# A change to a kernel

A Trainium2 kernel in raw Bass. Each change is traced through the code before it is run; then its result is given, and at the end why.

## The inputs

From the reference program:

~~~python
kernel_name = 'mk_decoder_preln_d2_seqx_r2_93de48'
~~~

The reference program's inputs, by name, type and shape:

~~~text
x: float32 [2, 2048, 512]
ctx_1024: float32 [2, 77, 512]
mask_BxSxS2_ff1: float32 [2, 2048, 77]
L0_attn_Wq: float32 [512, 512]
L0_attn_bq: float32 [512]
L0_attn_Wk: float32 [512, 512]
L0_attn_bk: float32 [512]
L0_attn_Wv: float32 [512, 512]
L0_attn_bv: float32 [512]
L0_xattn_Wq: float32 [512, 512]
L0_xattn_bq: float32 [512]
L0_xattn_Wk: float32 [512, 512]
L0_xattn_bk: float32 [512]
L0_xattn_Wv: float32 [512, 512]
L0_xattn_bv: float32 [512]
L0_ffn_qweights: int32 [6, 512, 512]
L0_ffn_scales: float32 [6, 512, 32]
L0_ffn_biases: float32 [6, 512]
L0_ffn_lora_a: float32 [6, 32, 512]
L0_ffn_lora_b: float32 [6, 512, 32]
L0_ffn_ln_gamma: float32 [3, 512]
L0_ffn_ln_beta: float32 [3, 512]
L1_attn_Wq: float32 [512, 512]
L1_attn_bq: float32 [512]
L1_attn_Wk: float32 [512, 512]
L1_attn_bk: float32 [512]
L1_attn_Wv: float32 [512, 512]
L1_attn_bv: float32 [512]
L1_attn_k_kernel: float32 [512, 1024]
L1_attn_k_D: float32 [512]
L1_attn_ssm_kernel: float32 [512, 1024]
L1_attn_D: float32 [512]
L1_attn_Wo: float32 [512, 512]
L1_attn_bo: float32 [512]
L1_xattn_Wq: float32 [512, 512]
L1_xattn_Wk: float32 [512, 512]
L1_xattn_Wv: float32 [512, 512]
L1_xattn_Wo: float32 [512, 512]
L1_ffn_gate_kernel: float32 [512, 64]
L1_ffn_w0: float32 [64, 512, 1024]
L1_ffn_w1: float32 [64, 512, 1024]
L1_ffn_wo: float32 [64, 1024, 512]
~~~

## The kernel

This version passes the check below. Parts that the changes do not touch are left out, as marked.

~~~python
import numpy as np
import concourse.bass as bass
from concourse import mybir
from contextlib import ExitStack
F32 = mybir.dt.float32
I32 = mybir.dt.int32
U32 = mybir.dt.uint32
ALU = mybir.AluOpType
ACT = mybir.ActivationFunctionType
AX = mybir.AxisListType
P = 128
B, S, D = 2, 2048, 512
N = B * S
# ... lines 14 to 23 left out
    def __init__(self, st, name, per, unit=1, lead=1):
        self.sem = st.sem(name)
        self.per, self.unit, self.lead = per, unit, lead
# ... lines 27 to 41 left out
    def sb(self, name, shape, dt=F32):
        return self.ctx.enter_context(self.nc.sbuf_tensor(f"{self.name}_{name}", shape, dt, side=self.side))
# ... lines 44 to 50 left out
    def count(self, name, per, unit=1, lead=1):
# ... lines 52 to 71 left out
def over_whole(eng, n, first, main):
    first()
# ... lines 74 to 83 left out
class Front:
    def __init__(self, st, ps, bank, src, x=None, xn=None, xT=None, norm=True, x_in=None):
        self.st, self.src, self.norm = st, src, norm
# ... lines 87 to 89 left out
        self.bank, self.ps = bank, ps
# ... lines 91 to 147 left out
    def turn(self, pe, c, p, ident, nb=2):
# ... lines 149 to 156 left out
        bank = self.ps[:, self.bank + j % nb, :]
# ... lines 158 to 164 left out
    def keep_tile(self, act, c, p, j, nb=2):
        act.wait_ge(*self.tp_done(c, j + 1))
        act.activation(self.xT[:, p, :, j * P:(j + 1) * P],
                       self.ps[:, self.bank + j % nb, :].rearrange("p (k t) -> p k t", k=KD),
                       ACT.Copy).then_inc(self.xT_done.sem, 1)
def stage_attention(nc, x_in, x_out, ident_d, tri_d, wqT, wkT, wv, bq, bk, bv):
    NJ = S // P
    with Stage(nc, "at") as st:
        ps = st.banks()
# ... lines 174 to 245 left out
        after = lambda b, g, it: b * NW + WIDE.index((g, it)) + 1
        def wide_after(j):
            if j < 4:
                return range(4 * j, 4 * j + 4)
            mine = [n for n, (g, _) in enumerate(WIDE) if g == j // 4 - 1]
# ... lines 251 to 267 left out
        def _(sp):
# ... lines 269 to 285 left out
            sp.dma_start(bqT[:, :], bq.rearrange("(k p) -> p k", p=P), allow_slow_non_contiguous=True).then_inc(consts_in, 16)
# ... lines 287 to 420 left out
        def _(act):
            def keep(c):
                for j in range(TJ):
                    act.wait_ge(x_mm, part(c, j))
                    t = (c % CB) * TJ + j
                    act.activation(xT[:, :, t * P:(t + 1) * P], ps[:, j % 2, :].rearrange("p (k t) -> p k t", k=KD), ACT.Copy).then_inc(xT_done, 1)
# ... lines 427 to 434 left out
            for m in range(KD):
                act.wait_ge(m_mm, m + 1)
                act.activation(m_w[:, m, :], ps[:, 4 + m, :], ACT.Copy).then_inc(m_set, 1)
# ... lines 438 to 459 left out
        def _(pe):
            def turn(c):
# ... lines 462 to 510 left out
            turn(0)
            pe.wait_ge(m_set, KD)
            pe.wait_ge(u_set, 3)
            for b in range(B):
                for ci in range(1, CB):
                    turn(b * CB + ci)
# ... lines 517 to 536 left out
                if b + 1 < B:
                    turn((b + 1) * CB)
                for n in wide_after(NJ):
                    wide(b, n)
def pick(t, b):
# ... lines 542 to 546 left out
    return v.rearrange(f"p o {' '.join(rest)} -> p (o {rest[0]}) {' '.join(rest[1:])}")
# ... lines 548 to 554 left out
def open_cross(nc, tag, side, x_in, ident_d, ctxT_d, wq, wk, wv, bq=None, bk=None, bv=None, edge=False):
    st = Stage(nc, tag, side)
    st.y = st.sb("y", [P, 2, TJ, D]) if edge else None
    st.tail = st.sem("tail")
    st.ident = st.sb("ident", [P, P])
    st.ctxT = st.sb("ctxT", [P, KD, B * SK])
    st.wk = st.sb("wk", [P, KD, D])
    st.wv = st.sb("wv", [P, KD, D])
    st.wq = st.sb("wq", [P, KD, D])
    st.x = st.sb("x", [P, XR, TJ, D])
    st.bias = st.sb("bias", [P, 3, KD])
    st.bvB = st.sb("bvB", [SK, D])
    st.ident_in = st.sem("ident_in")
    st.c_ld = st.sem("c_ld")
    st.k_ld = [st.sem(f"k_ld{k}") for k in range(KD)]
    st.v_ld = st.sem("v_ld")
    st.b_ld = st.sem("b_ld")
    st.q_in = st.sem("q_in")
    st.x_ld = [st.sem(f"x_ld{r}") for r in range(XR)]
    def early(sp):
# ... lines 575 to 580 left out
        if bq is not None:
            sp.dma_start(st.bias[:, 1, :], bk.rearrange("(k p) -> p k", p=P), allow_slow_non_contiguous=True).then_inc(st.b_ld, 16)
            sp.dma_start(st.bvB[:, :], bv.rearrange("(o n) -> o n", o=1).to_broadcast([SK, D])).then_inc(st.b_ld, 16)
            sp.dma_start(st.bias[:, 0, :], bq.rearrange("(k p) -> p k", p=P), allow_slow_non_contiguous=True).then_inc(st.b_ld, 16)
        sp.dma_start(st.wq[:, :, :], weight_view(wq)).then_inc(st.q_in, 16)
    st.early = early
    return st
def stage_cross(nc, st, ahead, nxt, x_in, x_out, mask_d, biased=False, wo=None, xn_out=None):
    HB = H // 2
    U = 2 * TJ
    G = NC * U
# ... lines 592 to 595 left out
    scale = 1.0 / float(np.sqrt(HD))
# ... lines 597 to 599 left out
    with st:
        ps = st.banks()
# ... lines 602 to 641 left out
        v_set = st.sem("v_set")
# ... lines 643 to 682 left out
        for g in range(-U, END):
# ... lines 684 to 687 left out
            for c in range(NC):
                for t in range(TJ):
                    if turn_step(c, t) == g:
                        side.append(("turn", c * TJ + t))
# ... lines 692 to 698 left out
        def freed(events, n):
# ... lines 700 to 702 left out
            return {"turn": xT_done, "q": q_done, "out": y_done}[kind], i + 1
        side_at = {e: n for n, e in enumerate(side)}
        wide_at = {e: n for n, e in enumerate(wide)}
# ... lines 706 to 804 left out
        def _(dve):
# ... lines 806 to 892 left out
            for b in range(B):
                dve.wait_ge(kv_mm, KD + b + 1)
                if biased:
                    dve.wait_ge(b_ld, 48)
                    dve.tensor_tensor(v_s[:, b], ps[0:SK, 6 + b, :], bvB[:, :], ALU.add).then_inc(v_set, 1)
                else:
                    dve.tensor_copy(v_s[:, b], ps[0:SK, 6 + b, :]).then_inc(v_set, 1)
# ... lines 900 to 937 left out
        def _(act):
            def keep(c, t):
# ... lines 940 to 942 left out
                act.activation(xT[:, c % 2, :, t * P:(t + 1) * P], ps[:, 5, :].rearrange("p (k t) -> p k t", k=KD), ACT.Copy).then_inc(xT_done, 1)
            def keep_q(c, m):
# ... lines 945 to 950 left out
                else:
                    i = act.activation(qT[:, c % 2, m, :], bank, ACT.Copy, scale=scale)
                i.then_inc(q_done, 1)
            def keep_row(T):
# ... lines 955 to 957 left out
                act.activation(rxT[:, T % 4].rearrange("p k t -> p (k t)"), ps[:, 5, :], ACT.Copy).then_inc(nxt.xT_done, 1)
            def keep_logits(k):
# ... lines 960 to 963 left out
                act.activation(nxt.lg[:, c % 2, t:t + 2, :].rearrange("p t e -> p (t e)"), ps[:, 5, 0:2 * NE], ACT.Copy).then_inc(nxt.lg_done, 1)
            def keep_ranks(c):
# ... lines 966 to 968 left out
                act.activation(rk[:, :], ps[:, 5, 0:(TJ + 1) * NE], ACT.Copy).then_inc(rank_kept, 1)
# ... lines 970 to 972 left out
            for m in range(KD):
                act.wait_ge(kv_mm, m + 1)
                for h in range(4):
                    q = slice(h * HD, (h + 1) * HD)
# ... lines 977 to 980 left out
                    else:
                        i = act.activation(dst, src, ACT.Copy)
                i.then_inc(k_set, 1)
            if biased:
                act.activation(bias[:, 2, :], bias[:, 0, :], ACT.Copy, scale=scale).then_inc(bias_set, 1)
# ... lines 986 to 990 left out
            for g in range(END if onward else G + LV):
                v = g - LV
                if 0 <= v < G:
# ... lines 994 to 997 left out
                    act.activation(oT[:, T % 2, 2 * half:2 * half + 2, :].rearrange("p k t -> p (k t)"), ps[:, 4, 0:2 * P], ACT.Copy).then_inc(o_done, 1)
                v = g - LT
                if 0 <= v < G:
# ... lines 1001 to 1003 left out
                    act.activation(pT[:, v % 2].rearrange("s (b h) t -> s b h t", b=2),
                                   ps[0:SK, 2:4, :].rearrange("s b (h t) -> s b h t", h=4), ACT.Copy).then_inc(pT_done, 1)
# ... lines 1006 to 1026 left out
        def _(pe):
            def turn(c, t):
                n = side_at["turn", c * TJ + t]
# ... lines 1030 to 1044 left out
            def score(g):
# ... lines 1046 to 1053 left out
                for mm in range(2):
                    m = 2 * half + mm
                    for o in range(2):
                        rows = slice(o * P // 2, (o + 1) * P // 2)
                        i = pe.matmul(ps[:, o, mm * 2 * SK:(mm + 1) * 2 * SK], qT[rows, c % 2, m, j * P:(j + 1) * P], kblk[rows, c // CB, m, :],
# ... lines 1059 to 1125 left out
            for t in range(TJ):
                turn(0, t)
            pe.wait_ge(q_in, 16)
            pe.wait_ge(v_set, B)
# ... lines 1130 to 1135 left out
            for g in range(END if onward else G + LO + 1):
# ... lines 1137 to 1146 left out
                for c in range(1, NC):
                    for t in range(TJ):
                        if turn_step(c, t) == g:
                            turn(c, t)
# ... lines 1151 to 1160 left out
def open_ffn(nc, side, x_in, ident_d, qw, scT, la, lbT):
    R = la.shape[1]
    st = Stage(nc, "ff", side)
    st.R = R
    st.ident = st.sb("ident", [P, P])
    st.tail = st.sem("tail")
    st.x = st.sb("x", [P, 2, TJ, D])
    st.qi = st.sb("qi", [P, KD, D], I32)
    st.sc = st.sb("sc", [P, KD, D])
    st.la = st.sb("la", [KD * R, 2, P])
    st.lb = st.sb("lb", [KD * R, 2, D])
    st.ident_in = st.sem("ident_in")
    st.x_in = [st.sem("x_in0"), st.sem("x_in1")]
    st.q_in = st.sem("q_in")
    st.lora_in = st.sem("lora_in")
    def load_w(sp, b, i):
# ... lines 1177 to 1180 left out
        if i == 0:
            for k in range(KD):
                rows = slice(k * R, (k + 1) * R)
                sp.dma_start(st.la[rows], la[2 * b:2 * b + 2, :, k * P:(k + 1) * P].rearrange("i r d -> r i d")).then_inc(st.lora_in, 16)
                sp.dma_start(st.lb[rows], lbT[2 * b:2 * b + 2].rearrange("i r d -> r i d")).then_inc(st.lora_in, 16)
# ... lines 1186 to 1189 left out
    st.load_w, st.early = load_w, early
    return st
def stage_ffn(nc, st, nxt, x_in, x_out, bias, gamma, beta):
# ... lines 1193 to 1198 left out
    with st:
        ps = st.banks()
# ... lines 1201 to 1264 left out
        unit_at = {u: g for g, u in enumerate(units)}
# ... lines 1266 to 1272 left out
        for n, (b, i, k) in enumerate(QUARTERS):
# ... lines 1274 to 1296 left out
        def rows(s, u=None):
            c = s % NC
            return slice(c * CH, (c + 1) * CH) if u is None else slice(c * CH + u * P, c * CH + (u + 1) * P)
        lora_bank = lambda n: n if n < KD else side_bank(("l", n))
        lo, hi = slice(0, HW), slice(HW, D)
# ... lines 1302 to 1366 left out
        def _(pool):
# ... lines 1368 to 1391 left out
            def mix_rows(s, tb):
# ... lines 1393 to 1400 left out
                a11, a12 = hT[:, 0:HK, rows(s, tb)], hT[:, HK:KD, rows(s, tb)]
                a21, a22 = hT[:, 0:HK, rows(s, tb + 2)], hT[:, HK:KD, rows(s, tb + 2)]
# ... lines 1403 to 1454 left out
        def _(dve):
# ... lines 1456 to 1564 left out
            def places(g):
# ... lines 1566 to 1568 left out
                first = rows(s).start
                return [hT[:, tb + 2 * r, first + h * HW:first + (h + 1) * HW] for r in range(2) for h in range(2)]
# ... lines 1571 to 1638 left out
        def _(act):
# ... lines 1640 to 1653 left out
            def keep(c, j):
                act.wait_ge(x_mm, part(c, j))
                act.activation(hT[:, :, rows(c, j)], ps[:, side_bank(("x", c, j)), :].rearrange("p (k t) -> p k t", k=KD), ACT.Copy).then_inc(hT_set, 1)
# ... lines 1657 to 1689 left out
        def _(pe):
# ... lines 1691 to 1694 left out
            def turn(c, j):
# ... lines 1696 to 1706 left out
            def lora(n):
                b, i, k = QUARTERS[n]
                span = slice(k * st.R, (k + 1) * st.R)
# ... lines 1710 to 1713 left out
            def product(bank, lhs, rhs, first):
                for k in range(HK):
                    i = pe.matmul(bank[:, 0:HW], lhs[:, k], rhs[:, k], start=first and k == 0, stop=k == HK - 1, skip_group_check=not first)
                return i
            def operands(g):
                kind, s, tb = units[g]
                v = w[:, s // NC % 2, kind]
                mine, next_ = slice(tb * P, (tb + 1) * P), slice(HW + tb * P, HW + (tb + 1) * P)
                if kind == FIRST:
                    h = lambda k, u: hT[:, k:k + HK, rows(s, u)]
# ... lines 1724 to 1755 left out
            def side_work(g, slot):
                kind, s, tb = units[g]
                if kind == FIRST:
# ... lines 1759 to 1764 left out
                    if slot == 2 - tb and s == 0:
                        for j in (2 * tb, 2 * tb + 1):
                            turn(1, j)
# ... lines 1768 to 1770 left out
                else:
                    if slot == 1 - tb and s + 2 < NC:
                        for j in (2 * tb, 2 * tb + 1):
                            turn(s + 2, j)
# ... lines 1775 to 1829 left out
            def whole(g):
# ... lines 1831 to 1836 left out
                for i in range(2):
# ... lines 1838 to 1842 left out
                    for k in range(KD):
                        o = pe.matmul(bank[:, k * P:(k + 1) * P], hT[:, k, rows(s, u)], ident[:, :], start=False, stop=k == KD - 1)
# ... lines 1845 to 1853 left out
            for j in range(TJ):
                turn(0, j)
# ... lines 1856 to 1864 left out
    st = Stage(nc, tag, side)
    st.tail = st.sem("tail")
    st.ident = st.sb("ident", [P, P])
    st.x0 = st.sb("x0", [P, TJ, D])
    st.ident_in = st.sem("ident_in")
    st.x_in = [st.sem("x_in0"), st.sem("x_in1")]
# ... lines 1871 to 1873 left out
    st.early = early
    return st
def stage_project(nc, st, nxt, x_in, outs, ws, biases):
# ... lines 1877 to 1884 left out
    with st:
        ps = st.banks()
# ... lines 1887 to 1905 left out
        low = lambda n: slice(n * NPC, (n + 1) * NPC)
        high = lambda n: slice(NH + n * NPC, NH + (n + 1) * NPC)
# ... lines 1908 to 2052 left out
        def _(pe):
# ... lines 2054 to 2056 left out
            def product(bank, lhs, rhs, first):
                for k in range(HK):
                    i = pe.matmul(bank[:, 0:NPC], lhs[:, k], rhs[:, k], start=first and k == 0, stop=k == HK - 1, skip_group_check=not first)
                return i
            def rows(c, tb, right, lower):
# ... lines 2062 to 2065 left out
            def p4(g):
# ... lines 2067 to 2070 left out
                product(ps[:, g % 2], rows(c, tb, 1, 1), t_s[:, T4, :, low(n)], False).then_inc(p4_mm, 1)
            f.turn(pe, 0, 0, ident)
            pe.wait_ge(wl_in, 32)
            for g in range(W):
# ... lines 2075 to 2081 left out
                product(a, rows(c, tb, 0, 0), wl[:, 0:HK, low(n)], True).then_inc(p1_mm, 1)
# ... lines 2083 to 2086 left out
                product(b, rows(c, tb, 1, 0), wl[:, HK:, low(n)], True).then_inc(p2_mm, 1)
# ... lines 2088 to 2092 left out
                if g >= 2:
                    pe.wait_ge(c12_done, g - 1)
                pe.wait_ge(s_done, 4 * c + 1)
                product(e, mixed(c, tb, S1), t_s[:, T1, :, low(n)], True).then_inc(p5_mm, 1)
                if u == UC - 1 and c + 1 < NC:
                    f.turn_tile(pe, c + 1, 1 - c % 2, 2, ident)
                if g == 0:
                    pe.wait_ge(t_done, 2)
                pe.wait_ge(c11_set, g + 1)
                pe.wait_ge(s_done, 4 * c + 2)
                product(a, mixed(c, tb, S2), t_s[:, T2, :, low(n)], False).then_inc(p6_mm, 1)
                if u == UC - 1 and c + 1 < NC:
                    f.turn_tile(pe, c + 1, 1 - c % 2, 3, ident)
                pe.wait_ge(c22_set, g + 1)
                pe.wait_ge(s_done, 4 * c + 3)
                product(e, mixed(c, tb, S4), wh[:, HK:, low(n)], False).then_inc(p3_mm, 1)
                if g == 0:
                    pe.wait_ge(t_done, 3)
                pe.wait_ge(c12_set, g + 1)
# ... lines 2112 to 2119 stand in the diff
    t = np.arange(RT)
    lo = P // RES
# ... lines 2122 to 2143 stand in the diff
    return v.rearrange("(p i) (h d) -> p i h d", i=UN, d=CW)[:, :, hh, :]
# ... lines 2145 to 2152 stand in the diff
    st.gain_in = st.sem("gain_in")
    st.tab_in = [st.sem(n) for n in ("split_in", "fwd_in", "inv_in", "join_in")]
    st.x_in = [st.sem("x_in0"), st.sem("x_in1")]
    def early(sp):
        sp.dma_start(st.xin[:, 0], half_rows(kkT, 0)).then_inc(st.x_in[0], 16)
        for i, v in enumerate((kd, dd)):
            sp.dma_start(st.gain[:, :, i, :], v.rearrange("(o h d) -> o h d", o=1, h=D // CW)).then_inc(st.gain_in, 16)
# ... lines 2160 to 2166 stand in the diff
def stage_conv(nc, st, k_in, v_in, kv_d, y_out, kkT, ssT):
    NH = D // CW
    steps = []
    for hh in range(NH):
        for conv in range(2):
            steps.append((hh, conv, None, None))
            steps += [(hh, conv, b, s) for b in range(B) for s in range(2)]
    NST = len(steps)
    is_seg = [b is not None for _, _, b, _ in steps]
    seg_of = [sum(is_seg[:n]) for n in range(NST)]
    hat_of = [n - seg_of[n] for n in range(NST)]
    step_of = [n for n in range(NST) if is_seg[n]]
    split, fwd, inv, join, gain, xin = st.split, st.fwd, st.inv, st.join, st.gain, st.xin
    gain_in, x_in = st.gain_in, st.x_in
    with st:
        ps = st.banks()
# ... lines 2183 to 2189 stand in the diff
        y = st.sb("y", [P, 2, 2, 512])
        v1 = st.sb("v1", [P, 2, 4, CW])
        vt = st.sb("vt", [P, 2, 2, UN, CW])
        v_in_s = [st.sem(f"v_in{p}") for p in range(3)]
        stored = [st.sem(f"stored{p}") for p in range(3)]
        tapped = st.sem("tapped")
        aux_mm = st.sem("aux_mm")
        aux_act = st.sem("aux_act")
        aux_dve = st.sem("aux_dve")
        gt_in = [[st.sem(f"gt_in{p}{q}") for q in range(2)] for p in range(2)]
        z_mm = st.sem("z_mm")
        hat_set = st.sem("hat_set")
        z0_set = st.sem("z0_set")
        zp_done = st.sem("zp_done")
        m_done = st.sem("m_done")
        y_done = st.sem("y_done")
        v_mm = st.sem("v_mm")
        v_set = st.sem("v_set")
        vt_in = [[st.sem(f"vt_in{p}{q}") for q in range(4)] for p in range(2)]
        block = st.ctx.enter_context(nc.Block())
        units = [("split", 0, u) for u in range(8)]
        slot_units = {}
        for n in range(NST + 1):
            for q in range(4):
                mine = []
                if q < 2 and n + 1 < NST:
                    mine = [("split", n + 1, 4 * q + u) for u in range(4)]
                if q >= 2 and n and is_seg[n - 1]:
                    mine = [("join", n - 1, 2 * (q - 2) + u) for u in range(2)]
                slot_units[n, q] = range(len(units), len(units) + len(mine))
                units += mine
        unit_at = {u: a for a, u in enumerate(units)}
        by_dve = [kind == "join" and steps[n][1] == 0 for kind, n, _ in units]
        def taken(a):
            sem = aux_dve if by_dve[a] else aux_act
            return sem, sum(1 for e in by_dve[:a + 1] if e == by_dve[a])
        def group(n, q):
            return 4 * n + q + 1
        def seg_group(n, q):
            return 4 * seg_of[n] + q + 1
        def hat_group(n, q):
            return 4 * hat_of[n] + q + 1
        def zero_group(n, q):
            return 4 * sum(1 for i in range(n) if steps[i][3] == 0) + q + 1
        def one_group(n, q):
            return 4 * sum(1 for i in range(n) if steps[i][3] == 1) + q + 1
        def z_free(n, q):
            if not is_seg[n]:
                return [(hat_set, 2 * hat_group(n, q))]
# ... lines 2239 to 2245 stand in the diff
        def seg_rows(t, n):
            hh, _, b, s = steps[n]
            first = b * S + s * (S // 2)
            return half_rows(t[first:first + S // 2, :], hh)
        @block.sync
        def _(sp):
            def load_x(n):
                hh, conv, b, s = steps[n]
                if n >= 2:
                    sp.wait_ge(aux_mm, unit_at["split", n - 2, 7] + 1)
                    st.plain(sp)
                if b is None:
                    src = half_rows((kkT, ssT)[conv], hh)
                elif conv == 0:
                    src = seg_rows(k_in, n)
                else:
                    e = seg_of[n] - 4
                    sp.wait_ge(stored[e % 3], 16 * (e // 3 + 1))
                    st.plain(sp)
                    src = seg_rows(kv_d, n)
                sp.dma_start(xin[:, n % 2], src).then_inc(x_in[n % 2], 16)
            def load_v(n):
                e = seg_of[n]
                if e >= 3:
                    sp.wait_ge(stored[e % 3], 16 * (e // 3))
                    st.plain(sp)
                sp.dma_start(vb[:, e % 3], seg_rows(v_in, n)).then_inc(v_in_s[e % 3], 16)
            def spread(n, q):
                if n >= 2:
                    sp.wait_ge(z_mm, group(n - 2, 2 * q + 1))
                    st.plain(sp)
                sp.wait_ge(*taken(unit_at["split", n, 4 * q + 3]))
                st.plain(sp)
                for r in range(8):
                    sp.dma_start(gt[:, n % 2, 8 * q + r, :], g1[16 * r:16 * r + 16, q]).then_inc(gt_in[n % 2][q], 16)
            def gather(n, q):
                e = seg_of[n]
# ... lines 2283 to 2289 stand in the diff
                    sp.dma_start(vt[16 * r:16 * r + 16, e % 2, q // 2], v1[:, q % 2, a, :]).then_inc(vt_in[e % 2][q], 16)
            def store(n):
                e = seg_of[n]
                sp.wait_ge(*taken(unit_at["join", n, 3]))
                st.plain(sp)
                dst = kv_d if steps[n][1] == 0 else y_out
                sp.dma_start(seg_rows(dst, n), vb[:, e % 3]).then_inc(stored[e % 3], 16)
            spread(0, 0)
            spread(0, 1)
            for n in range(NST + 1):
                for q in range(4):
                    if slot_back(n, q):
                        gather(*slot_back(n, q))
                    if q == 0 and n < NST and is_seg[n] and steps[n][1] == 0:
                        load_v(n)
                    if q == 0 and n + 2 < NST and n == 0:
                        load_x(2)
                    if q == 2 and n + 3 < NST:
# ... lines 2308 to 2316 left out
        def _(act):
            def take(a):
# ... lines 2319 to 2323 left out
                if kind == "split":
                    if n and u % 4 == 0:
                        prior = n - 1
                        act.wait_ge(gt_in[prior % 2][u // 4], 128 * (prior // 2 + 1))
                    act.activation(g1[:, u // 4, 2 * (u % 4):2 * (u % 4) + 2, :].rearrange("p i d -> p (i d)"), bank, ACT.Copy).then_inc(aux_act, 1)
                else:
                    e = seg_of[n]
                    if e >= 3 and u == 0:
                        act.wait_ge(stored[e % 3], 16 * (e // 3))
                    act.activation(vb[:, e % 3, 2 * u:2 * u + 2, :].rearrange("p i d -> p (i d)"), bank, ACT.Copy).then_inc(aux_act, 1)
            for a in range(8):
                take(a)
            for n in range(NST + 1):
                for q in range(4):
                    if n < NST:
                        hh, conv, b, s = steps[n]
                        if not is_seg[n]:
                            act.wait_ge(z_mm, group(n, q))
# ... lines 2342 to 2355 stand in the diff
                        act.wait_ge(v_mm, h + 1)
# ... lines 2357 to 2364 stand in the diff
        def _(dve):
            def tap(n):
                hh, conv, _, _ = steps[n]
                dve.wait_ge(x_in[n % 2], 16 * (n // 2 + 1))
                dve.tensor_tensor(xin[0:1, n % 2, 0, :], xin[0:1, n % 2, 0, :], gain[0:1, hh, conv, :], ALU.add).then_inc(tapped, 1)
            def point(n, q):
# ... lines 2371 to 2378 stand in the diff
                else:
                    dve.wait_ge(z_mm, group(n, q))
# ... lines 2381 to 2388 stand in the diff
                if g > 1:
                    dve.wait_ge(y_done, 2 * (g - 1))
                for i, (z, h) in enumerate(((zr, 0), (zi, 1), (zr, 1), (zi, 0))):
                    dve.tensor_tensor(m[:, i, :], z, hat[:, q, h, :], ALU.mult).then_inc(m_done, 1)
                if g > 2:
                    dve.wait_ge(v_mm, g - 2)
                dve.wait_ge(m_done, 4 * (g - 1) + 2)
                dve.tensor_tensor(y[:, g % 2, 0, :], m[:, 0, :], m[:, 1, :], ALU.subtract).then_inc(y_done, 1)
                dve.wait_ge(m_done, 4 * g)
                dve.tensor_tensor(y[:, g % 2, 1, :], m[:, 2, :], m[:, 3, :], ALU.add).then_inc(y_done, 1)
            def take(a):
                if not by_dve[a]:
                    return
                _, n, u = units[a]
                e = seg_of[n]
                dve.wait_ge(aux_mm, a + 1)
                if u == 0:
                    dve.wait_ge(v_in_s[e % 3], 16 * sum(1 for i in range(e % 3, e + 1, 3) if steps[step_of[i]][1] == 0))
# ... lines 2407 to 2410 left out
            for n in range(NST + 1):
                for q in range(4):
# ... lines 2413 to 2416 left out
                    for a in slot_units[n, q]:
                        take(a)
        @block.tensor
        def _(pe):
            def aux(a):
                kind, n, u = units[a]
                if a >= 2:
                    pe.wait_ge(*taken(a - 2))
                bank = ps[:, a % 2, :]
                if kind == "split":
                    if u == 0:
                        if is_seg[n]:
                            pe.wait_ge(x_in[n % 2], 16 * (n // 2 + 1))
                        else:
                            pe.wait_ge(tapped, hat_of[n] + 1)
                    rows = xin[:, n % 2, 2 * (u % 4):2 * (u % 4) + 2, :].rearrange("p i d -> p (i d)")
                    i = pe.matmul(bank, split[:, u // 4, :], rows, start=True, stop=True)
                else:
                    e = seg_of[n]
                    if u == 0:
                        for q in range(4):
                            pe.wait_ge(vt_in[e % 2][q], 64 * (e // 2 + 1))
                    for q in range(2):
                        rows = vt[:, e % 2, q, 2 * u:2 * u + 2, :].rearrange("p i d -> p (i d)")
                        i = pe.matmul(bank, join[:, q, :], rows, start=q == 0, stop=q == 1)
                i.then_inc(aux_mm, 1)
# ... lines 2443 to 2469 stand in the diff
                aux(a)
            for i in range(1, 4):
                pe.wait_ge(st.tab_in[i], 16)
            spectrum(0, 0)
            for n in range(NST + 1):
# ... lines 2475 to 2485 stand in the diff
        out = st.sb("out", [P, 2, TJ, D])
        ident = st.sb("ident", [P, P])
        w = st.sb("w", [P, KD, D])
        bias = st.sb("bias", [P, D])
        qb = st.sb("q", [P, 2, TJ, D])
        xr = st.sb("xr", [P, 2, TJ, D])
        xb = st.sb("xb", [P, 2, TJ, D])
        f = Front(st, ps, 6, y_in)
        ident_in = st.sem("ident_in")
        w_in = st.sem("w_in")
        bias_in = st.sem("bias_in")
        first_in = [st.sem(f"first_in{j}") for j in range(TJ)]
        q_ld = [st.sem("q_ld0"), st.sem("q_ld1")]
        x_ld = [st.sem("x_ld0"), st.sem("x_ld1")]
        xb_done = st.count("xb_done", 1)
        o_mm = st.count("o_mm", TJ)
        o_done = st.count("o_done", TJ)
        stored = [st.sem("stored0"), st.sem("stored1")]
# ... lines 2504 to 2507 left out
        def _(sp):
            sp.dma_start(ident[:, :], ident_d).then_inc(ident_in, 16)
            def ahead(c, p):
                f.load(sp, c, p)
                sp.dma_start(qb[:, p], chunk_rows(q_in, c)).then_inc(q_ld[p], 16)
                rows(c, p)
            def rows(c, p):
# ... lines 2515 to 2517 left out
            def first():
# ... lines 2519 to 2523 left out
                rows(0, 0)
# ... lines 2525 to 2542 left out
            over_whole(sp, NC, first, main)
# ... lines 2544 to 2555 left out
        def _(dve):
# ... lines 2557 to 2567 left out
            def first():
# ... lines 2569 to 2579 left out
            over_whole(dve, NC, first, main)
# ... lines 2581 to 2591 left out
        def _(pe):
# ... lines 2593 to 2604 left out
            def first():
                turn_idle(pe, ps[:, 0], ident, 24)
                f.turn(pe, 0, 0, ident)
                pe.wait_ge(w_in, 16)
            over_whole(pe, NC, first, main)
NE, FF = 64, 1024
NTL = N // P
G = 64
# ... lines 2613 to 2622 left out
SPAN = DUMP + P
NBUF = 2
RND = float(2 ** 23)
def open_route(nc, tag, side, table, ident_d, gate, consts):
# ... lines 2627 to 2629 left out
    st = Stage(nc, tag, side)
    st.tail = st.sem("tail")
    st.ident = st.sb("ident", [P, P])
    st.gate = st.sb("gate", [P, KD, NE])
    st.before = st.sb("before", [P, P])
    st.iota = st.sb("iota", [P, NE])
    st.region = st.sb("region", [P, NE])
    st.step_buf = st.sb("step_buf", [P, NE])
    st.ranks = st.sb("ranks", [P, NE])
    st.places = st.sb("places", [P, NE])
    st.tiles = st.sb("tiles", [HALF, NG])
    st.token = st.sb("token", [P, NTL])
    st.ones = st.sb("ones", [P, P])
    st.lg = st.sb("lg", [P, 2, TJ, NE])
    st.work = st.sb("work", E3)
    st.at = st.sb("at", [P, NE])
    st.tw = st.sb("tw", [P, 2, NTL, 2])
    st.slot = st.sb("slot", [P, 2, NTL], U32)
    oh = st.sb("oh", [P, 2, 2] + E3[1:])
    both = st.sb("both", [P, 2, TJ + 1, NE])
# ... lines 2650 to 2656 left out
    st.consts_in = st.sem("consts_in")
    st.table_clear = st.sem("table_clear")
    st.one_set = st.sem("one_set")
    st.t_mm = st.sem("t_mm")
    st.xT_done = st.sem("xT_done")
    st.l_mm = st.sem("l_mm")
    st.lg_done = st.sem("lg_done")
    st.picked = st.sem("picked")
    st.both_done = st.sem("both_done")
    st.rank_mm = st.sem("rank_mm")
    st.rank_read = st.sem("rank_read")
    st.scattered = [st.sem("scattered0"), st.sem("scattered1")]
# ... lines 2669 to 2671 left out
    st.ready = 16 * (9 + KD)
# ... lines 2673 to 2675 left out
    iota, lg, work, at, tw, slot = st.iota, st.lg, st.work, st.at, st.tw, st.slot
# ... lines 2677 to 2724 left out
    def count_up(dve, c, bank):
        p = c % 2
        mine = slice(c * TJ, c * TJ + TJ)
# ... lines 2728 to 2734 left out
    def place(dve, c, i):
        p = c % 2
        mine = slice(c * TJ, c * TJ + TJ)
# ... lines 2738 to 2759 left out
    st.early, st.preset, st.step, st.begin, st.choose_first, st.choose_second, st.pair = early, preset, step, begin, choose_first, choose_second, pair
    st.weigh, st.count_up, st.place, st.scatter, st.rank_rows, st.count = weigh, count_up, place, scatter, rank_rows, count
    return st
def stage_route(nc, st, nxt, xn_d, table, own_d, out_d):
    ident, iota, region, step_buf, tiles, token, ones, work, at = st.ident, st.iota, st.region, st.step_buf, st.tiles, st.token, st.ones, st.work, st.at
# ... lines 2765 to 2767 left out
        ps = st.banks()
# ... lines 2769 to 2897 left out
    st = Stage(nc, tag, side)
    st.ident = st.sb("ident", [P, P])
    st.part = st.sb("part", [P, 2])
    st.own = st.sb("own", [1, 3 * NSLOT + 1 + 2 * NE], I32)
    st.own_in = st.sem("own_in")
    st.raw = st.sb("raw", [P, 4, 2])
    st.raw_x = st.sb("raw_x", [P, 4, G // LANES, 2])
    st.raw_in = [st.sem(f"raw_in{p}") for p in range(4)]
    st.raw_x_in = [st.sem(f"raw_x_in{p}") for p in range(4)]
    st.shelf = [st.sb(f"shelf{n}", [P, NBUF, KD * FF]) for n in range(3)]
    st.consts_in = st.sem("consts_in")
    st.w_in = [st.sem(f"w{n}_in") for n in range(3)]
# ... lines 2910 to 2917 left out
    def entry(eng, at, top, low=0):
# ... lines 2919 to 2926 left out
    st.shelve, st.early, st.entry, st.fetch = shelve, early, entry, fetch
    return st
def stage_experts(nc, st, xn_d, table, out_d):
# ... lines 2930 to 2935 left out
    with st:
        ps = st.banks()
# ... lines 2938 to 2963 left out
        def rounds(eng, first, main):
            n = eng.value_load(own[0:1, 3 * NS:3 * NS + 1], min_val=2 * N // G // 4 - 1, max_val=NS // 4 - 1)
            first()
# ... lines 2967 to 2997 left out
        def _(pool):
# ... lines 2999 to 3008 left out
            def first():
# ... lines 3010 to 3023 left out
            n = rounds(pool, first, main)
# ... lines 3025 to 3028 left out
        def _(dve):
# ... lines 3030 to 3063 left out
            def first():
# ... lines 3065 to 3090 left out
            rounds(dve, first, main)
        @block.scalar
        def _(act):
# ... lines 3094 to 3097 left out
            def place(c):
# ... lines 3099 to 3102 left out
                act.activation(w_s[2][:, :], pick(shelf[2], buf), ACT.Copy).then_inc(w_set[2].sem, 1)
# ... lines 3104 to 3107 left out
            def first():
# ... lines 3109 to 3122 left out
            rounds(act, first, main)
        @block.tensor
        def _(pe):
# ... lines 3126 to 3151 left out
            def first():
# ... lines 3153 to 3159 left out
            rounds(pe, first, main)
def expert_places():
    rank = np.arange(NE)
    fold = np.minimum(2 * rank, 2 * NE - 1 - 2 * rank)
    pair, mate = fold // 2, fold % 2
    half = NE // 4
    return 2 * np.where(pair < half, 2 * pair, 2 * (pair - half) + 1) + mate
def shape_constants():
    f = np.float32
    j = np.arange(P)
    e = np.arange(NE)
    causal = np.where(np.arange(SK)[None] <= np.arange(S)[:, None], 0.0, NEG).astype(f)
    cv = transform_tables()
    return {
        "ident": np.eye(P, dtype=f),
        "tri": np.where(j[None] < j[:, None], NEG, 0.0).astype(f),
        "causal": np.concatenate([causal] * B),
        "t_split": cv[0], "t_fwd": cv[1], "t_inv": cv[2], "t_join": cv[3],
        "before": (j[:, None] < j[None]).astype(f),
        "iota": (e - NE).astype(f)[None],
        "region": (e * N).astype(f)[None],
        "ranks": e.astype(f)[None],
        "places": expert_places().astype(f)[None],
        "step_buf": ((e + 1) % NBUF - e % NBUF).astype(f)[None],
        "tiles": np.arange(NSLOT).reshape(HALF, NG).astype(f),
        "token": (j[:, None] + P * np.arange(NTL)[None]).astype(f),
        "pad": np.tile(np.stack([N + np.arange(G), np.zeros(G)], 1).astype(f), (SPAN // P, 1)).reshape(1, -1),
        "queue": np.stack([j // G, j // LANES], 1).astype(f),
    }
def build_decoder(nc, t, out):
    def rows(name, n=N, w=D, dt=F32):
        return nc.dram_tensor(name, (n, w), dt).ap()
    x1, x2, x3, x4 = (rows(n) for n in ("x1", "x2", "x3", "x4"))
    x5 = out[0:N, :]
    k, v, q, kv, y = (rows(n) for n in ("conv_k", "conv_v", "conv_q", "conv_kv", "conv_y"))
    ident = t["ident"]
    a = lambda n: t["L0_attn_" + n]
    stage_attention(nc, t["x"], x1, ident, t["tri"], a("Wq"), a("Wk"), a("Wv"), a("bq"), a("bk"), a("bv"))
    xn = rows("moe_xn", N + G)
    table = rows("slot_token", SPAN * G, 2)
    own = rows("tile_expert", 1, 3 * NSLOT + 1 + 2 * NE, I32)
    a = lambda n: t["L0_xattn_" + n]
    xa = open_cross(nc, "xa", "left", x1, ident, t["ctxT"], a("Wq"), a("Wk"), a("Wv"), a("bq"), a("bk"), a("bv"), edge=True)
# ... lines 3203 to 3209 left out
    stage_project(nc, pr, cv, x3, [k, v, q], [b("Wk"), b("Wv"), b("Wq")], [b("bk"), b("bv"), b("bq")])
# ... lines 3211 to 3220 left out
def laid_out(inputs):
    t = {n: np.asarray(v) for n, v in inputs.items()}
    t["x"] = t["x"].reshape(N, D)
    t["mask"] = t.pop("mask_BxSxS2_ff1").reshape(N, SK)
    t["ctxT"] = t.pop("ctx_1024").reshape(B * SK, D).T
# ... lines 3226 to 3230 left out
    for n in ("L1_ffn_w0", "L1_ffn_w1"):
        t[n] = t[n].reshape(NE, D, FF // P, QUADS, LANES).transpose(0, 1, 3, 2, 4).reshape(NE, D, FF)
    t.update(shape_constants())
    return {n: np.ascontiguousarray(v) for n, v in t.items()}
def kernel(**inputs):
# ... lines 3236 to 3243 left out
    return r.results[0]["out"][:N].reshape(B, S, D)
~~~

## The check

Each version is built for the chip and then run in the instruction-level simulator with its race detector on. The run must end, and the outputs must be finite and agree with the reference within bounds. A version can fail by a data race, a semaphore race, a deadlock, NaN or inf, wrong values, a read of memory that it has not written, or a refusal by the build. The simulator fills memory that was never written with NaN and refuses most reads of bytes that still belong to an earlier tile.

## Change 1, to the kernel above

~~~diff
--- before.py
+++ after.py
@@ -2112,8 +2112,8 @@
                 pe.wait_ge(s_done, 4 * c + 4)
                 product(a, mixed(c, tb, S3), t_s[:, T3, :, low(n)], False).then_inc(p7_mm, 1)
             p4(W - 1)
-RES = 16
-RT = 64
+RES = 32
+RT = 32
 RORDER = list(range(0, RES, 2)) + list(range(1, RES, 2))
 def transform_tables():
     j = np.arange(RES)
@@ -2122,22 +2122,23 @@
     one = np.eye(lo)
     split = np.zeros((RES, lo, RES, 2, lo))
     join = np.zeros((RES, 2, lo, RES, lo))
-    fwd = np.zeros((2, RT, RES, 2, RT))
-    inv = np.zeros((2, RT, RES // 2, 2, 2, RT))
-    for r, g in enumerate(RORDER):
-        turn = np.pi * (2 * g + 1) * j / 32
+    fwd = np.zeros((2, 2, RT, RES // 2, 2, RT))
+    inv = np.zeros((4, RT, RES // 8, 2, 2, 2, RT))
+    for n, g in enumerate(RORDER):
+        r, o = n // 2, n % 2
+        turn = np.pi * (2 * g + 1) * j / (2 * RES)
         for ri, w in enumerate((np.cos(turn), np.sin(turn))):
-            split[:, :, r, ri, :] = w[:, None, None] * one
-            join[r, ri] = (one[:, None, :] * w[None, :, None]) / 1024
+            split[:, :, n, ri, :] = w[:, None, None] * one
+            join[n, ri] = (one[:, None, :] * w[None, :, None]) / 1024
         phi = t[:, None] * (np.pi * (2 * g + 1) / 2048 + 2 * np.pi * t[None] / RT)
         c, d = np.cos(phi), np.sin(phi)
-        fwd[0, :, r, 0], fwd[1, :, r, 0] = c, -d
-        fwd[0, :, r, 1], fwd[1, :, r, 1] = d, c
-        inv[r % 2, :, r // 2, 0, 0], inv[r % 2, :, r // 2, 1, 0] = c.T, d.T
-        inv[r % 2, :, r // 2, 0, 1], inv[r % 2, :, r // 2, 1, 1] = -d.T, c.T
+        fwd[o, 0, :, r, 0], fwd[o, 1, :, r, 0] = c, -d
+        fwd[o, 0, :, r, 1], fwd[o, 1, :, r, 1] = d, c
+        inv[r % 4, :, r // 4, o, 0, 0], inv[r % 4, :, r // 4, o, 1, 0] = c.T, d.T
+        inv[r % 4, :, r // 4, o, 0, 1], inv[r % 4, :, r // 4, o, 1, 1] = -d.T, c.T
     f = np.float32
-    return (split.reshape(P, 2 * P).astype(f), fwd.reshape(P, RES * P).astype(f),
-            inv.reshape(P, RES * P).astype(f), join.reshape(2, P, P).transpose(1, 0, 2).reshape(P, 2 * P).astype(f))
+    return (split.reshape(P, 2 * P).astype(f), fwd.reshape(P, RES * RT).astype(f),
+            inv.reshape(P, RES * RT).astype(f), join.reshape(2, P, P).transpose(1, 0, 2).reshape(P, 2 * P).astype(f))
 CW = 256
 UN = 8
 def half_rows(v, hh):
@@ -2145,8 +2146,8 @@
 def open_conv(nc, side, k_in, kkT, kd, dd, tables_d):
     st = Stage(nc, "cv", side)
     st.split = st.sb("split", [P, 2, P])
-    st.fwd = st.sb("fwd", [P, RES, 2, RT])
-    st.inv = st.sb("inv", [P, RES // 2, 2, P])
+    st.fwd = st.sb("fwd", [P, RES // 2, 2, RT])
+    st.inv = st.sb("inv", [P, RES // 8, 2, 2, 2 * RT])
     st.join = st.sb("join", [P, 2, P])
     st.gain = st.sb("gain", [1, D // CW, 2, CW])
     st.xin = st.sb("xin", [P, 2, UN, CW])
@@ -2160,7 +2161,7 @@
         sp.dma_start(st.split.rearrange("p a b -> p (a b)"), tables_d[0]).then_inc(st.tab_in[0], 16)
         sp.dma_start(st.fwd.rearrange("p a b c -> p (a b c)"), tables_d[1]).then_inc(st.tab_in[1], 16)
         sp.dma_start(st.xin[:, 1], half_rows(k_in[0:S // 2, :], 0)).then_inc(st.x_in[1], 16)
-        sp.dma_start(st.inv.rearrange("p a b c -> p (a b c)"), tables_d[2]).then_inc(st.tab_in[2], 16)
+        sp.dma_start(st.inv.rearrange("p a b c d -> p (a b c d)"), tables_d[2]).then_inc(st.tab_in[2], 16)
         sp.dma_start(st.join.rearrange("p a b -> p (a b)"), tables_d[3]).then_inc(st.tab_in[3], 16)
     st.early = early
     return st
@@ -2183,7 +2184,7 @@
         hat = st.sb("hat", [P, 4, 2, 512])
         vb = st.sb("vb", [P, 3, UN, CW])
         g1 = st.sb("g1", [P, 2, UN, CW])
-        gt = st.sb("gt", [P, 2, RES, CW])
+        gt = st.sb("gt", [P, 2, RES // 2, CW])
         z0 = st.sb("z0", [P, 4, 2, 512])
         zp = st.sb("zp", [P, 2, 512])
         m = st.sb("m", [P, 4, 512])
@@ -2239,7 +2240,9 @@
             if steps[n][3] == 0:
                 return [(z0_set, 2 * zero_group(n, q))]
             return [(zp_done, 2 * one_group(n, q))]
-        z_bank = lambda n, q: 2 + 2 * (q % 2)
+        ZB, VB = 2, 4
+        z_part = lambda ri: ps[:, ZB:ZB + 2, ri * CW:(ri + 1) * CW]
+        by_o = lambda v: v.rearrange("p (o d) -> p o d", o=2)
         def slot_back(n, q):
             pn, pq = (n, q - 1) if q else (n - 1, 3)
             return (pn, pq) if 0 <= pn < NST and is_seg[pn] else None
@@ -2283,7 +2286,7 @@
                 if e >= 2:
                     sp.wait_ge(aux_mm, unit_at["join", step_of[e - 2], 3] + 1)
                     st.plain(sp)
-                sp.wait_ge(v_set, 2 * seg_group(n, q))
+                sp.wait_ge(v_set, seg_group(n, q))
                 st.plain(sp)
                 for a in range(4):
                     r = 4 * (q % 2) + a
@@ -2342,14 +2345,14 @@
                             if n:
                                 act.wait_ge(m_done, 4 * seg_group(n - 1, q))
                             for ri in range(2):
-                                act.activation(hat[:, q, ri, :], ps[:, z_bank(n, q) + ri, :], ACT.Copy).then_inc(hat_set, 1)
+                                act.activation(by_o(hat[:, q, ri, :]), z_part(ri), ACT.Copy).then_inc(hat_set, 1)
                         elif s == 0:
                             act.wait_ge(z_mm, group(n, q))
                             ones = sum(1 for i in range(n) if steps[i][3] == 1)
                             if ones:
                                 act.wait_ge(zp_done, 2 * (4 * (ones - 1) + q + 1))
                             for ri in range(2):
-                                act.activation(z0[:, q, ri, :], ps[:, z_bank(n, q) + ri, :], ACT.Copy).then_inc(z0_set, 1)
+                                act.activation(by_o(z0[:, q, ri, :]), z_part(ri), ACT.Copy).then_inc(z0_set, 1)
                     if slot_back(n, q):
                         bn, bq = slot_back(n, q)
                         h = seg_group(bn, bq) - 1
@@ -2357,8 +2360,7 @@
                         if h >= 2:
                             pe_, pq = (h - 2) // 4, (h - 2) % 4
                             act.wait_ge(vt_in[pe_ % 2][pq], 64 * (pe_ // 2 + 1))
-                        for o in range(2):
-                            act.activation(v1[:, bq % 2, o::2, :], ps[:, 6 + o, :].rearrange("p (a d) -> p a d", a=2), ACT.Copy).then_inc(v_set, 1)
+                        act.activation(v1[:, bq % 2], ps[:, VB:VB + 4, 0:CW], ACT.Copy).then_inc(v_set, 1)
                     for a in slot_units[n, q]:
                         take(a)
         @block.vector
@@ -2371,8 +2373,6 @@
                 s = steps[n][3]
                 sign = 1 if q < 2 else -1
                 g = seg_group(n, q)
-                bank = z_bank(n, q)
-                zr, zi = ps[:, bank, :], ps[:, bank + 1, :]
                 if s == 0:
                     dve.wait_ge(z0_set, 2 * zero_group(n, q))
                     zr, zi = z0[:, q, 0, :], z0[:, q, 1, :]
@@ -2381,8 +2381,8 @@
                     dve.wait_ge(m_done, 4 * (g - 1))
                     dve.wait_ge(z0_set, 2 * zero_group(n - 1, q))
                     a, b = (ALU.add, ALU.subtract) if sign > 0 else (ALU.subtract, ALU.add)
-                    dve.tensor_tensor(zp[:, 0, :], zr, z0[:, q, 1, :], a).then_inc(zp_done, 1)
-                    dve.tensor_tensor(zp[:, 1, :], zi, z0[:, q, 0, :], b).then_inc(zp_done, 1)
+                    dve.tensor_tensor(by_o(zp[:, 0, :]), z_part(0), by_o(z0[:, q, 1, :]), a).then_inc(zp_done, 1)
+                    dve.tensor_tensor(by_o(zp[:, 1, :]), z_part(1), by_o(z0[:, q, 0, :]), b).then_inc(zp_done, 1)
                     zr, zi = zp[:, 0, :], zp[:, 1, :]
                     dve.wait_ge(zp_done, 2 * one_group(n, q))
                 dve.wait_ge(hat_set, 2 * (4 * hat_of[n] - 4 + q + 1))
@@ -2443,27 +2443,28 @@
             def spectrum(n, q):
                 if q % 2 == 0:
                     pe.wait_ge(gt_in[n % 2][q // 2], 128 * (n // 2 + 1))
-                if group(n, q) > 2:
-                    for w in z_free(*((n, q - 2) if q >= 2 else (n - 1, q + 2))):
+                if group(n, q) > 1:
+                    for w in z_free(*((n, q - 1) if q else (n - 1, 3))):
                         pe.wait_ge(*w)
-                for u in range(2):
-                    for ri in range(2):
+                for ri in range(2):
+                    for c in range(4):
                         for o in range(2):
-                            r = 4 * q + 2 * u + o
-                            i = pe.matmul(ps[o * RT:(o + 1) * RT, z_bank(n, q) + ri, u * CW:(u + 1) * CW], fwd[:, r, ri, :],
-                                          gt[:, n % 2, r, :], start=True, stop=True)
+                            r = 4 * q + c
+                            rows = slice(2 * o * RT, 2 * (o + 1) * RT)
+                            i = pe.matmul(ps[c * RT:(c + 1) * RT, ZB + o, ri * CW:(ri + 1) * CW], fwd[rows, r, ri, :],
+                                          gt[rows, n % 2, r, :], start=True, stop=True)
                 i.then_inc(z_mm, 1)
             def back(n, q):
                 g = seg_group(n, q)
                 pe.wait_ge(y_done, 2 * g)
                 if g > 1:
-                    pe.wait_ge(v_set, 2 * (g - 1))
-                for u in range(2):
-                    for ri in range(2):
+                    pe.wait_ge(v_set, g - 1)
+                for ri in range(2):
+                    for c in range(4):
                         for o in range(2):
-                            rows = slice(o * RT, (o + 1) * RT)
-                            i = pe.matmul(ps[:, 6 + o, u * CW:(u + 1) * CW], inv[rows, 2 * q + u, ri, :],
-                                          y[rows, g % 2, ri, u * CW:(u + 1) * CW], start=ri == 0, stop=ri == 1)
+                            rows = slice(c * RT, (c + 1) * RT)
+                            i = pe.matmul(ps[2 * o * RT:2 * (o + 1) * RT, VB + c, 0:CW], inv[rows, q, o, ri, :],
+                                          y[rows, g % 2, ri, o * CW:(o + 1) * CW], start=ri == 0, stop=ri == 1)
                 i.then_inc(v_mm, 1)
             pe.wait_ge(st.tab_in[0], 16)
             for a in range(8):
@@ -2475,11 +2476,11 @@
                 for q in range(4):
                     if slot_back(n, q):
                         back(*slot_back(n, q))
+                    for a in slot_units[n, q]:
+                        aux(a)
                     nxt = (n, q + 1) if q < 3 else (n + 1, 0)
                     if nxt[0] < NST:
                         spectrum(*nxt)
-                    for a in slot_units[n, q]:
-                        aux(a)
 def stage_gated_out(nc, tag, nxt, x_in, y_in, q_in, x_out, ident_d, wo, bo):
     with Stage(nc, tag) as st:
         ps = st.banks()
~~~

### Trace

1. The diff, in order.
 - `RES`/`RT` go from 16/64 to 32/32, and `lo` becomes 4.
 - All four tables are relaid. `st.fwd` becomes [P,16,2,32] and `st.inv` [P,4,2,2,64]; the DMA rearrange of `st.inv` follows.
 - `gt` has `RES // 2` slots.
 - `z_bank` gives way to `ZB, VB = 2, 4`, `z_part` and `by_o`.
 - `gather` waits for `seg_group` on `v_set` instead of twice that.
 - ACT's hat, z0 and v1 copies and DVE's two zp operations take new views. `v_set` gets one increment per group.
 - `spectrum` and `back` have new tiles, banks and waits. On PE, `aux` moves before `spectrum`.

2. Table shapes. `split` is 32·4 by 32·2·4 = 128 × 256. `fwd` is 2·2·32 = 128 by 16·2·32 = 1024 = `RES * RT`, and `st.fwd` holds 16·2·32 = 1024. `inv` is 4·32 = 128 by 4·2·2·2·32 = 1024, and `st.inv` holds 4·2·2·64 = 1024. `join` is 256 × 128, folded to 128 × 256. `gt` stays at 16 slots. `fwd` and `inv` shrink from 8 KiB to 4 KiB per partition, so space is no issue. The declaration of the DRAM tables is in lines left out.

3. Is the transform still the same kind? `half_rows` puts row 8p+i at partition p. With p = 4j+l, row = 32j+t, t = 8l+i in 0..31. `phi` has frequency f = 2g+1+128k, and its j part is π(2g+1)·32j/2048 = π(2g+1)j/64, which is `turn`. The leftover is 128k·32j·π/2048 = 2πkj, a whole turn. The residues 1..63 mod 128 are one from each conjugate pair, 1024 complex values in all, so `/ 1024` is right. For segment 1 the shift by 1024 depends on g's parity. `RORDER` puts 16 even g first, and q covers n = 8q..8q+7, so `q < 2` still means even g.

4. Does `spread` feed `fwd`'s rows? It copies `g1[16 * r:16 * r + 16, q]` into slot 8q+r. A g1 partition is 8n'+4ri+l, so sixteen hold n' = 2r and 2r+1. Expanded by i = 8 that is 64o+32ri+t, matching `fwd[o, ri, :, r]` with n = 2(8q+r)+o. For q=1, r=7 the slot is 15, in range.

5. `spectrum(n, q)`: `rows` = 0..63 or 64..127, lhsT [64,32], rhs [64,256], output partitions 32c..32c+31, bank 2+o, columns 256ri on. For q=0, c=0, o=0: slot 0, bank 2. For q=3, c=3, o=1: slot 15, partitions 96..127, bank 3. Can two row tiles meet in one bank? The Trainium skill's page on PSUM says different row tiles must not write one bank at once. Here row half o always goes to bank 2+o, so they never meet. Each write has `start=True, stop=True`. The ri=1 start clears bits only, and the ri=0 data stays.

6. Single-buffered Z. `spectrum(0,1)` waits `z_free(0,0)` = `hat_set` 2, both ACT copies of group 1. `spectrum(1,0)` waits `z_free(0,3)` = `hat_set` 8. For an s=0 step the PSUM reader is only ACT, counted by `z0_set`; for s=1 only DVE's two zp operations, counted by `zp_done`. The point code for s=0 reads z0, not PSUM. Every reader is covered, and ACT and DVE never read banks 2 and 3 in the same group.

7. Views. `z_part(ri)` is [P,2,256]; `by_o(hat[:, q, ri, :])` is [P,2,256]. Each DVE operation has one PSUM input and one SBUF input. Columns are o·256+d in hat, z0, zp, m and y alike, and partitions are 32c+k, so the products stay aligned.

8. `back`: `rows` = 32c.., lhsT `inv[rows, q, o, ri, :]` [32,64], rhs `y[rows, g % 2, ri, o*CW:...]` [32,256], output partitions 64o..64o+63 of bank 4+c. The table stored n at `inv[r % 4, :, r // 4, o]` with r = 4q+c, the same index. Row tile c writes only bank 4+c, so no collision among row tiles. Start partitions are 0/32/64/96, all permitted by the TensorE page.

9. Does interleaving break accumulation? At ri=0, (c,o=0) starts in bank 4+c, quadrants 0–1, then (c,o=1) starts in quadrants 2–3 of that bank. The PSUM page makes the zero region bank × written quadrants, so the second start leaves the first's bits. At ri=1 both add. Whether the group check distinguishes partitions is not visible. Since its groups belong to separate zero regions, no fault follows from the printed code.

10. v1 and join. ACT copies `ps[:, VB:VB + 4, 0:CW]` [P,4,256] to `v1[:, bq % 2]`. Slot a = c. `gather` sends it to partitions 16r.. with r = 4(q%2)+a; v1 partition 64o+32ri+8l+i lands at 16r+8o+4ri+l, index i. `join` row is 8n+4ri+l with n = 2r+o within half q//2: the same. Its columns 4j+l are the original p.

11. `v_set` now rises once per group. The printed waits are `gather` at `seg_group(n, q)` and `back` at g−1: g=1 none, g=2 waits for 1. Both need all earlier copies exactly. v1 reuse is still guarded by `vt_in` for h−2, and y reuse by `v_mm` g−2.

12. Could the new PE order deadlock? Slot (0,0): `aux` for split 1 waits `taken(a - 2)`; ACT first needs z_mm 1, from the earlier `spectrum(0,0)`, copies hat, then takes. Its g1 wait needs `spread(0, 0)`, issued at the start. Then `spectrum(0,1)` waits hat_set 2, already possible.
 Middle slot (2,0): `back(1,3)` needs y_done from DVE's prior slot. ACT needs v_mm from that `back`, ahead of `aux`. DVE's `point(2,0)` needs z_mm group(2,0), issued in slot (1,3), and zp then frees `spectrum(2,1)`.
 Joins in slot (2,2) need `gather(1,3)`, fed by `back(1,3)` in slot (2,0).
 A later split needing `stored` depends on joins in earlier slots, and moving `aux` ahead of `spectrum` removes a dependency rather than adding one. Last slots (NST, q) only run backs and joins. DVE's loop lines 2413–2416 are left out; they are unchanged.

13. Other banks: aux uses 0 and 1, Z 2 and 3, V 4 to 7; no overlap. Old names `z_bank`, `bank`, `zr` have no printed leftover: the s=1 branch uses `z_part`, then sets zr, zi.

14. Forecast: no fault found. The riskiest new access is `back`'s accumulation in partition halves of one bank from 32-row tiles. It is closed by `VB + c` tied to `rows`, by the disjoint quadrants, and by `pe.wait_ge(v_set, g - 1)`. What remains is a possible objection to the tile shapes or to the interleaved groups.

Verdict before the run: it passes the check (chance of passing: 84 in 100).

### Result

The version passed the check. It also gave the right result on a Trainium2 chip.

## Why change 1 passed

A near version failed with a data race:

~~~text
PsumBankConflict: PSUM bank conflict (core 0): PE WRITE(cv_ps) and the earlier PE WRITE(cv_ps) both use PSUM bank 3, partitions 0-31, and nothing orders them: the earlier instruction is PE instruction #5238 and engine PE is only synchronized with PE instructions through #5234. PSUM collision: two Tensor Engine matmuls from different row tiles (stationary operands at SBUF partitions 64 and 0, tiling mode 64x32) write the same PSUM bank quadrant (partitions 0-31 and 0-31) without ordering. The PE array runs different row tiles of one tiling mode concurrently; on trn2 this is NRT error 1004 (PSUM_COLLISION) at 4 or more fp32 columns per matmul and silently wrong sums at 1-2 columns.
[cut]
~~~

From that version to this one:

~~~diff
--- before.py
+++ after.py
@@ -2242,4 +2242,6 @@
             return [(zp_done, 2 * one_group(n, q))]
         ZB, VB = 2, 4
+        z_part = lambda ri: ps[:, ZB:ZB + 2, ri * CW:(ri + 1) * CW]
+        by_o = lambda v: v.rearrange("p (o d) -> p o d", o=2)
         def slot_back(n, q):
             pn, pq = (n, q - 1) if q else (n - 1, 3)
@@ -2344,5 +2346,5 @@
                                 act.wait_ge(m_done, 4 * seg_group(n - 1, q))
                             for ri in range(2):
-                                act.activation(hat[:, q, ri, :], ps[:, ZB + ri, :], ACT.Copy).then_inc(hat_set, 1)
+                                act.activation(by_o(hat[:, q, ri, :]), z_part(ri), ACT.Copy).then_inc(hat_set, 1)
                         elif s == 0:
                             act.wait_ge(z_mm, group(n, q))
@@ -2351,5 +2353,5 @@
                                 act.wait_ge(zp_done, 2 * (4 * (ones - 1) + q + 1))
                             for ri in range(2):
-                                act.activation(z0[:, q, ri, :], ps[:, ZB + ri, :], ACT.Copy).then_inc(z0_set, 1)
+                                act.activation(by_o(z0[:, q, ri, :]), z_part(ri), ACT.Copy).then_inc(z0_set, 1)
                     if slot_back(n, q):
                         bn, bq = slot_back(n, q)
@@ -2372,5 +2374,4 @@
                 sign = 1 if q < 2 else -1
                 g = seg_group(n, q)
-                zr, zi = ps[:, ZB, :], ps[:, ZB + 1, :]
                 if s == 0:
                     dve.wait_ge(z0_set, 2 * zero_group(n, q))
@@ -2381,6 +2382,6 @@
                     dve.wait_ge(z0_set, 2 * zero_group(n - 1, q))
                     a, b = (ALU.add, ALU.subtract) if sign > 0 else (ALU.subtract, ALU.add)
-                    dve.tensor_tensor(zp[:, 0, :], zr, z0[:, q, 1, :], a).then_inc(zp_done, 1)
-                    dve.tensor_tensor(zp[:, 1, :], zi, z0[:, q, 0, :], b).then_inc(zp_done, 1)
+                    dve.tensor_tensor(by_o(zp[:, 0, :]), z_part(0), by_o(z0[:, q, 1, :]), a).then_inc(zp_done, 1)
+                    dve.tensor_tensor(by_o(zp[:, 1, :]), z_part(1), by_o(z0[:, q, 0, :]), b).then_inc(zp_done, 1)
                     zr, zi = zp[:, 0, :], zp[:, 1, :]
                     dve.wait_ge(zp_done, 2 * one_group(n, q))
@@ -2446,10 +2447,10 @@
                     for w in z_free(*((n, q - 1) if q else (n - 1, 3))):
                         pe.wait_ge(*w)
-                for first in range(2):
+                for ri in range(2):
                     for c in range(4):
                         for o in range(2):
-                            ri, r = (first + o) % 2, 4 * q + c
+                            r = 4 * q + c
                             rows = slice(2 * o * RT, 2 * (o + 1) * RT)
-                            i = pe.matmul(ps[c * RT:(c + 1) * RT, ZB + ri, o * CW:(o + 1) * CW], fwd[rows, r, ri, :],
+                            i = pe.matmul(ps[c * RT:(c + 1) * RT, ZB + o, ri * CW:(ri + 1) * CW], fwd[rows, r, ri, :],
                                           gt[rows, n % 2, r, :], start=True, stop=True)
                 i.then_inc(z_mm, 1)
~~~

The riskiest place is Z in PSUM, now written by matmuls that contract over half the partitions each. In `spectrum`, `rows = slice(2 * o * RT, 2 * (o + 1) * RT)` gives o=0 row start 0 and o=1 row start 64. The target is `ps[c * RT:(c + 1) * RT, ZB + o, ...]`, so row start 0 writes only bank 2 and row start 64 only bank 3, for both ri and every c.

The rule is printed in the message and in the Trainium skill's page on PSUM: unordered matmuls from different row tiles of one tiling mode must not write one bank quadrant.

The near version wrote `ZB + ri` with `ri = (first + o) % 2`. For c=0, bank 3, partitions 0-31, was written from row start 64 (first=0, o=1) and later from row start 0 (first=1, o=0), with no wait between. Those are the bank, partitions and row starts of the message; they are likely the reported pair. Disjoint columns (`o * CW`) did not help.

Since o now selects the bank, the readers follow it: `z_part(ri)` gathers one ri from both banks, and `by_o` puts it at column o·256+d of hat, z0 and zp.

`back` keeps the same rule with `VB + c`: the row tile at 32c writes only bank 4+c. Reuse of the single Z buffer is ordered by `z_free` of the preceding group.

The trace in hindsight. The forecast was right. Step 5 decided it: row half o always goes to bank 2+o, which is exactly what the near version lacked; step 8 does the same for `back`.

Step 12 is false in "removes a dependency rather than adding one": on PE's queue `aux` no longer stands behind `spectrum`, but `spectrum(*nxt)` now stands behind the waits of `aux`, such as `taken(a - 2)` and `stored` by way of `x_in`. The passing run shows that this order completes.

Step 12 also rested on DVE's left-out loop lines, and step 2 on the left-out DRAM table declaration. The result settles the doubts of steps 9 and 14: the check accepted the tile shapes and the interleaved accumulation groups.

To carry over. When a matmul is split into row tiles, list for each PSUM bank and quadrant the start partitions of the operands that write it without ordering; disjoint columns do not separate two row tiles.
